# A change to a kernel

A Trainium2 kernel in Tile. Each change is traced through the code before it is run; then its result is given, and at the end why.

## The inputs

From the reference program:

~~~python
kernel_name = 'mk_conv_preact_d4_conv_nchw48_58f7f6'
~~~

The reference program's inputs, by name, type and shape:

~~~text
x: float32 [1, 48, 128, 128]
L0_conv_qkv_w: float32 [144, 48]
L0_conv_dw_w: float32 [144, 1, 3, 3]
L0_conv_proj_w: float32 [48, 48]
L0_conv_temperature: float32 [1, 1, 1]
L1_conv_down_w: float32 [48, 48, 5]
L1_conv_down_b: float32 [48]
L1_conv_right_w: float32 [48, 48, 5]
L1_conv_right_b: float32 [48]
L1_conv_left_w: float32 [48, 48, 5]
L1_conv_left_b: float32 [48]
L2_conv_w_hidden: float32 [288, 48, 1, 1]
L2_conv_b_hidden: float32 [288]
L2_conv_w_dw: float32 [288, 1, 3, 3]
L2_conv_b_dw: float32 [288]
L2_conv_gamma: float32 [96]
L2_conv_beta: float32 [96]
L2_conv_w_out: float32 [48, 96, 1, 1]
L2_conv_b_out: float32 [48]
L3_conv_A_log: float32 [192, 192]
L3_conv_D_param: float32 [192]
L3_conv_W_B: float32 [192, 192]
L3_conv_b_B: float32 [192]
L3_conv_W_C: float32 [192, 192]
L3_conv_b_C: float32 [192]
L3_conv_W_dt: float32 [192, 192]
L3_conv_b_dt: float32 [192]
~~~

## The kernel

This version passes the check below. Parts that the changes do not touch are left out, as marked.

~~~python
from contextlib import ExitStack
import numpy as np
import concourse.bass as bass
import concourse.tile as tile
from concourse import mybir
from concourse._compat import with_exitstack
F32 = mybir.dt.float32
F16 = mybir.dt.float16
AF = mybir.ActivationFunctionType
ALU = mybir.AluOpType
AX = mybir.AxisListType
PSUM = bass.MemoryType.PSUM
C = 48
H = W = 128
N = H * W
CH = 512
GAP = 49
SIGMOID_1 = 0.7310585786300049
class InOrder:
    def __init__(self, tc, engine):
        self.tc, self.engine, self.last = tc, engine, None
    def __getattr__(self, name):
        method = getattr(self.engine, name)
        def issue(*args, **kwargs):
            ins = method(*args, **kwargs).ins
            if self.last is not None:
                self.tc.add_manual_dep(
                    ins,
                    self.last.name,
# ... lines 30 to 34 left out
            self.last = ins
        return issue
def group_stats(nc, pool, psum, const, name="gn_ps"):
# ... lines 38 to 41 left out
    nc.tensor.matmul(pm, lhsT=gmat, rhs=mv[:, 0:1], start=True, stop=True)
    mean = pool.tile([C, 1], F32, name="gn_mean")
    nc.vector.tensor_copy(mean, pm)
    dev = pool.tile([C, 1], F32, name="gn_dev")
    nc.vector.tensor_sub(dev, mv[:, 0:1], mean)
    var = pool.tile([C, 1], F32, name="gn_var")
    nc.vector.scalar_tensor_tensor(var, dev, dev, mv[:, 1:2], ALU.mult, ALU.add)
    pv = psum.tile([C, 1], F32, name=name)
    nc.tensor.matmul(pv, lhsT=gmat, rhs=var, start=True, stop=True)
    std = pool.tile([C, 1], F32, name="gn_std")
    nc.vector.tensor_scalar_add(std, pv, 1e-5)
    nc.scalar.activation(std, std, AF.Sqrt)
    rstd = pool.tile([C, 1], F32, name="gn_rstd")
    nc.vector.reciprocal(rstd, std)
    return mean, rstd
def normalise(nc, out, in_, stats):
    mean, rstd = stats
# ... lines 59 to 75 stand in the diff
    wt = pool.tile([128, 4, cols], F32, name=name)
    nc.scalar.dma_start(wt.rearrange("c t o -> c (t o)"), dw)
    nc.vector.tensor_mul(wt, wt, w1)
    return wt
@with_exitstack
def attention(ctx, tc, xq, other, x1, const, ins):
    nc = tc.nc
    ident, blk, st = const["ident"], const["blk"], const["st"]
    NQ = N // CH
    HALF = N // 2
    kv = ctx.enter_context(tc.tile_pool(name="l0_kv", bufs=1))
    k = other[:, 0:HALF]
    v = other[:, HALF:N].rearrange("p (t c) -> p t c", c=64)
    proj = kv.tile([128, 64 + C], F32, name="proj")
    nc.vector.memset(proj, 0.0)
    for b in (0, 64):
        nc.sync.dma_start(proj[b : b + GAP, 0:C], ins["l0_proj"])
        nc.vector.memset(proj[b + 32 : b + 33, 64:], 1.0)
    temp = kv.tile([128, 1], F32, name="temp")
    nc.sync.dma_start(temp, ins["l0_temp"].to_broadcast([128, 1]))
# ... lines 96 to 100 left out
    with ExitStack() as a:
        act, pe = InOrder(tc, nc.scalar), InOrder(tc, nc.tensor)
        wp = a.enter_context(tc.tile_pool(name="l0_w", bufs=1))
        sp = a.enter_context(tc.tile_pool(name="l0_a", bufs=2))
        ps = a.enter_context(tc.tile_pool(name="l0_aps", bufs=4, space=PSUM))
        ps2 = a.enter_context(tc.tile_pool(name="l0_aps2", bufs=2, space=PSUM))
        ps1 = a.enter_context(tc.tile_pool(name="l0_aps1", bufs=1, space=PSUM))
        wt = packed_weights(nc, wp, "wt", ins["l0_w"], ins["l0_dw"], 192)
        for i in range(NQ):
            nc.vector.bn_stats(st[:, i, :], xq[0:C, i * CH : (i + 1) * CH])
        stats = group_stats(nc, wp, ps2, const, name="pss")
        R = 16
        NB = H // R
        S = W + 2
        bands = [wp.tile([128, R + 2, S], F32, name=f"band{i}") for i in range(2)]
        rests = [wp.tile([128, R, S], F32, name=f"rest{i}") for i in range(2)]
        for t in bands + rests:
            nc.gpsimd.memset(t, 0.0)
        def band(b):
            t, e = bands[b % 2], rests[b % 2]
            first = b * R - 1
            lo, hi = max(first, 0), min(first + R + 2, H)
            normalise(
                nc,
                t[0:C, lo - first : hi - first, 1 : W + 1],
                rows(xq[0:C, lo * W : hi * W]),
                stats,
            )
            if b == NB - 1:
                nc.gpsimd.memset(t[0:C, hi - first : hi - first + 1, :], 0.0)
# ... lines 131 to 135 left out
            flat = t.rearrange("c h w -> c (h w)")
            long = R * S - 2
            for n in range(2):
                for dx in range(3):
                    at = 64 * n + 16 * dx
                    nc.sync.dma_start(
                        e.rearrange("c h w -> c (h w)")[at : at + 16, 0:long],
                        flat[32:C, 2 * S + dx : 2 * S + dx + long],
                    )
            return t, e
        def conv(p, pv, te, y):
            t, e = te
            for n in range(2):
                for dx in range(3):
                    pe.matmul(
                        rows(p[n]),
                        lhsT=wt[:, dx, 0:128],
                        rhs=t[:, y + 4 * n : y + 4 * n + 4, dx : dx + W],
                        start=(dx == 0),
                        stop=False,
                    )
            def rest(out, n, c):
                at = 64 * n
                pe.matmul(
                    rows(out),
                    lhsT=wt[at : at + C, 3, c],
                    rhs=e[at : at + C, y + 4 * n : y + 4 * n + 4, 0:W],
                    start=False,
                    stop=True,
                )
            for n in range(2):
                rest(p[n], n, slice(0, 128))
            half = [pv[64 * n : 64 * n + 64] for n in range(2)]
            for dx in range(3):
                for n in range(2):
                    pe.matmul(
                        rows(half[n]),
                        lhsT=wt[:, dx, 128:192],
                        rhs=t[:, y + 4 * n : y + 4 * n + 4, dx : dx + W],
                        start=(dx == 0),
                        stop=False,
                    )
            for n in range(2):
                rest(half[n], n, slice(128, 192))
        def take(t0, p, pv):
            sqs, psss, nrms = [], [], []
            for n in range(2):
                sqs.append(sp.tile([128, CH], F32, name="sq"))
                act.activation(sqs[n], p[n], AF.Square)
            vt = sp.tile([128, CH], F32, name="vt")
            act.copy(vt, pv)
            for n in range(2):
                psss.append(ps2.tile([128, CH], F32, name="pss"))
                pe.matmul(psss[n], lhsT=blk, rhs=sqs[n], start=True, stop=True)
                nrms.append(sp.tile([128, CH], F32, name="nrm"))
                act.activation(nrms[n], psss[n], AF.Sqrt)
            pt = ps1.tile([128, 4, 2, 64], F32, name="pt")
            for i in range(4):
                pe.transpose(
                    pt[:, i].rearrange("t n c -> t (n c)"), vt[:, i * 128 : (i + 1) * 128], ident
                )
            kb = 64 * (t0 // HALF)
            tk = t0 % HALF
            left = []
            for n in range(2):
                nc.vector.tensor_scalar_max(nrms[n], nrms[n], 1e-12)
                rn = sp.tile([128, CH], F32, name="rn")
                nc.vector.reciprocal(rn, nrms[n])
                q = slice(t0 + n * CH, t0 + (n + 1) * CH)
                nc.vector.scalar_tensor_tensor(
                    xq[0:64, q], p[n][0:64], sgn[0:64], rn[0:64], ALU.mult, ALU.mult
                )
                left.append(q)
                nc.vector.tensor_mul(
                    k[kb : kb + 64, tk + n * CH : tk + (n + 1) * CH], p[n][64:128], rn[64:128]
                )
            nc.vector.tensor_copy(
                v[:, t0 // 128 : t0 // 128 + 8, :].rearrange("t (n i) c -> t i n c", n=2), pt
            )
            nc.gpsimd.memset(k[kb + 32 : kb + 33, tk : tk + 2 * CH], 1.0)
            nc.gpsimd.memset(v[:, t0 // 128 : t0 // 128 + 8, 32:33], 1.0)
            return left
        cur = band(0)
        left = []
        for b in range(NB):
            nxt = band(b + 1) if b + 1 < NB else None
            for y in range(0, R, 8):
                p = [ps.tile([128, CH], F32, name="p") for _ in range(2)]
                pv = ps1.tile([128, CH], F32, name="pv")
                conv(p, pv, cur, y)
                more = take((b * R + y) * W, p, pv)
                for q in left:
                    act.copy(xq[64:128, q], xq[0:64, q])
# ... lines 229 to 235 left out
        attend(tc, xq, k, v, x1, proj, absT, ident, st, ins, shifted=False)
    with near.Else():
        attend(tc, xq, k, v, x1, proj, absT, ident, st, ins, shifted=True)
@with_exitstack
def attend(ctx, tc, xq, k, v, x1, proj, absT, ident, st, ins, shifted):
# ... lines 241 to 246 left out
    ep = ctx.enter_context(tc.tile_pool(name="l0_e", bufs=2 * TOP))
    sp = ctx.enter_context(tc.tile_pool(name="l0_b", bufs=2))
# ... lines 249 to 342 left out
    for c in range(NQ):
        cols = slice(c * CH, (c + 1) * CH)
        if shifted and c + 1 < NQ:
            shift = Shift(c + 1)
        for n, run in enumerate(runs):
            es = [scores(cols, j) for j in run]
# ... lines 349 to 364 left out
            if n == 0:
                acc = ps_1.tile([128, CH], F32, name="acc")
            behind = [(acc, j, e) for j, e in zip(run, es)]
# ... lines 368 to 371 left out
def sweeps(ctx, tc, xq, other, x1, const, ins):
    nc = tc.nc
    pool = ctx.enter_context(tc.tile_pool(name="l1", bufs=1))
    ps1 = ctx.enter_context(tc.tile_pool(name="l1_ps1", bufs=1, space=PSUM))
    ps = ctx.enter_context(tc.tile_pool(name="l1_ps", bufs=2, space=PSUM))
    K = 64 + C
    E = 3
    S = W + 2 * E
    L = W + 1
    w = pool.tile([128, 3, 3, K], F32, name="w")
    nc.sync.dma_start(w, ins["l1_w"])
    wi = pool.tile([128, 3, K], F32, name="wi")
    nc.sync.dma_start(wi, ins["l1_wi"])
# ... lines 385 to 387 left out
    nc.gpsimd.memset(mask[64:128, W : W + 1], 0.0)
    t = other[:, 0 : S * S].rearrange("c (h s) -> c h s", s=S)
    u = xq[:, 0 : W * S].rearrange("c (w s) -> c w s", s=S)
    low, high = slice(0, E - 1), slice(S - E, S)
    def borders(b, lines):
        inside = slice(E - 1, E + W)
        nc.gpsimd.memset(b[32:64, lines, inside], 1.0)
# ... lines 395 to 397 left out
        nc.gpsimd.memset(b[64:K, lines, E + W - 1 : E + W], 0.0)
    borders(t, slice(E, E + H))
# ... lines 400 to 402 left out
    RN = 8
    for r in range(0, H, RN):
        for at, x in ((0, E), (64, E - 1)):
            nc.scalar.activation(
                t[at : at + C, E + r : E + r + RN, x : x + W],
                rows(xq[0:C, r * W : (r + RN) * W]),
# ... lines 409 to 412 left out
    borders(u, slice(0, W))
# ... lines 414 to 418 left out
    for h in range(1, H):
        steps.append((0, row(h), row(h), row(h - 1)))
    for h in range(H - 2, -1, -1):
        steps.append((0, row(h), row((h - 1) % H), row(h + 1)))
    for x in range(1, W):
        steps.append((1, col(x), col(x), col(x - 1)))
    for x in range(W - 2, -1, -1):
        steps.append((2, col(x), col(x), col(x + 1)))
    down, up, right = H - 1, 2 * (H - 1), 3 * (H - 1)
    def begin(n):
        which, _, inp, _ = steps[n]
        p = ps.tile([K, L], F32, name="p")
        nc.tensor.matmul(
            p, lhsT=wi[0:K, which, :], rhs=inp[0:K, E - 1 : E + W], start=True, stop=False
        )
        return p
    def turn(h):
        for at, y in ((0, E + h), (64, E + h - 1)):
            nc.scalar.copy(u[at : at + C, :, y], t[0:C, E + h, E : E + W])
    sums = {}
    for x, width in [(x, 16) for x in range(16, W, 16)] + [(8, 8), (4, 4), (0, 4)]:
        sums[x] = rows(other[0:C, 0:N])[:, :, x : x + width]
    todo, done = [], []
    def stretch():
        xr = todo.pop(0)
        nc.vector.bn_stats(const["st"][:, len(done), :], xr)
        done.append(xr)
    p = begin(0)
    for n, (which, out, inp, state) in enumerate(steps):
# ... lines 448 to 455 left out
        nxt = begin(n + 1) if n + 1 < len(steps) and n + 1 != up else None
        nc.vector.tensor_mul(out[0:K, E - 1 : E + W], p, mask[0:K])
        if n == down:
            turn(H - 1)
        if down <= n < up:
            turn(H - 2 - (n - down))
        if n + 1 == up:
            for r in range(0, N, 2048):
                nc.sync.dma_start(other[0:C, r : r + 2048], x1[:, r : r + 2048])
            nxt = begin(up)
        x = 4 * (H - 1) - 1 - n
        if n >= right and x in sums:
            xr = sums[x]
            nc.gpsimd.tensor_add(
                xr,
                xr,
                u[0:C, x : x + xr.shape[2], E : E + H].rearrange("c w h -> c h w"),
            )
            step = CH // xr.shape[2]
            todo += [xr[:, r : r + step] for r in range(0, H, step)]
        if n % 3 == 0 and len(todo) > 4:
            stretch()
        p = nxt
    while todo:
        stretch()
@with_exitstack
def patch_conv(ctx, tc, xq, other, const, ins):
    nc = tc.nc
# ... lines 484 to 508 stand in the diff
    nc.scalar.dma_start(beta, ins["l2_beta"].to_broadcast([128, C2]))
    wout = wp.tile([C2, C], F32, name="wout")
    nc.sync.dma_start(wout, ins["l2_wout"])
    bout = wp.tile([C, 1], F32, name="bout")
    nc.sync.dma_start(bout, ins["l2_bout"])
    def over_rows(ap):
# ... lines 515 to 591 stand in the diff
        y = sp.tile([128, G, C2], F32, name="y")
        nc.vector.tensor_sub(y, po, over_channels(mu))
        sq = sp.tile([128, G, C2], F32, name="sq")
        nc.scalar.activation(sq, y, AF.Square)
        var = sp.tile([128, G], F32, name="var")
        nc.vector.tensor_reduce(var, sq, AX.X, ALU.add)
        nc.vector.tensor_scalar(var, var, 1.0 / C2, 1e-5, ALU.mult, ALU.add)
        nc.scalar.activation(var, var, AF.Sqrt)
        nc.vector.reciprocal(var, var)
        nc.vector.tensor_mul(y, y, over_channels(var))
        nc.gpsimd.tensor_mul(y, y, over_rows(gamma))
        nc.gpsimd.tensor_add(y, y, over_rows(beta))
        nc.gpsimd.tensor_mul(y, y, qkv.pop(g)[:, :, 2 * C2 :])
        ys[g] = y
    def turn(g):
        y = ys.pop(g)
        pt = ps_o.tile([C2, G, 128], F32, name="po")
        for r in range(G):
            nc.tensor.transpose(pt[:, r, :], y[:, r, :], ident)
        yts[g] = sp.tile([C2, G, 128], F32, name="yt")
        nc.scalar.copy(yts[g], pt)
    def leave(g):
        pw = ps_o.tile([C, CH], F32, name="po")
        nc.tensor.matmul(
            pw, lhsT=wout, rhs=yts.pop(g).rearrange("c r w -> c (r w)"), start=True, stop=True
        )
        xc = xq[0:C, g * CH : (g + 1) * CH]
        nc.vector.scalar_tensor_tensor(xc, pw, bout, xc, ALU.add, ALU.add)
        nc.vector.bn_stats(const["st"][:, g, :], xc)
    NG = H // G
    fill(0)
    fill(RN)
    for g in range(NG + 3):
        if g % (RN // G) == 0 and (g // (RN // G) + 2) * RN < H:
            fill((g // (RN // G) + 2) * RN)
# ... lines 627 to 632 left out
        if g >= 3:
            turn(g - 3)
# ... lines 635 to 638 left out
        if g >= 3:
            leave(g - 3)
# ... lines 641 to 650 left out
def scan(ctx, tc, x3, const, ins, out):
    nc = tc.nc
    act, pe = InOrder(tc, nc.scalar), InOrder(tc, nc.tensor)
    ident = const["ident"]
    so = const["so"]
    C2 = 2 * C
    D = 4 * C
    L = CH
    NP = 2
    LC = NP * L
    NR = 16
    T = N // 4
    NCK = T // LC
    Q = D // 2
    P = 3
    NG = Q // P
    BK = 16
    NB = L // BK // 4
    wp = ctx.enter_context(tc.tile_pool(name="l3_w", bufs=1))
    ap = ctx.enter_context(tc.tile_pool(name="l3_a", bufs=2))
    sp = ctx.enter_context(tc.tile_pool(name="l3_s", bufs=1))
    hp = ctx.enter_context(tc.tile_pool(name="l3_h", bufs=2))
    bp = ctx.enter_context(tc.tile_pool(name="l3_b", bufs=3))
    ep = ctx.enter_context(tc.tile_pool(name="l3_e", bufs=2))
    dram = ctx.enter_context(tc.tile_pool(name="l3_y", bufs=1, space=bass.MemoryType.DRAM))
    dram2 = ctx.enter_context(tc.tile_pool(name="l3_dd", bufs=2, space=bass.MemoryType.DRAM))
    ps_a = ctx.enter_context(tc.tile_pool(name="l3_pa", bufs=2, space=PSUM))
    ps_y = ctx.enter_context(tc.tile_pool(name="l3_py", bufs=2, space=PSUM))
    ps_z = ctx.enter_context(tc.tile_pool(name="l3_pz", bufs=1, space=PSUM))
    ps_p = ctx.enter_context(tc.tile_pool(name="l3_pp", bufs=1, space=PSUM))
    def load(name, shape, eng):
        t = wp.tile(shape, F32, name=name)
        eng.dma_start(t, ins[f"l3_{name}"])
# ... lines 684 to 695 left out
    plus = ident[0:C2, 0:C2]
    minus = wp.tile([C2, C2], F32, name="minus")
    nc.scalar.mul(minus, plus, -1.0)
    sig = wp.tile([128, 128], F32, name="sig")
    nc.scalar.mul(sig, ident, SIGMOID_1)
    cw = wp.tile([128, 3, LC // BK, 2 * BK], F32, name="cw")
    nc.gpsimd.memset(cw, 0.0)
    carry = wp.tile([128, Q, 3], F32, name="carry")
    yd = dram.tile([D, T], F32, name="yd")
    yu = dram.tile([D, T], F32, name="yu")
# ... lines 706 to 708 left out
    def prepare(ci):
# ... lines 710 to 712 left out
        ct = sp.tile([128, 3, LC], F32, name="ct")
        us = []
        steps = []
        def first():
# ... lines 717 to 721 left out
            for part in range(NP):
                us.append(ap.tile([C2, 2, L], F32, name="xn"))
                src = x3[:, part * NR * W : (part + 1) * NR * W].rearrange(
                    "c (i a w) -> a c i w", a=2, w=W
                )
                raw = rows(ct[0:C2, part, :])
                for i in range(2):
                    nc.sync.dma_start(raw[i * C : (i + 1) * C], src[i])
            for part, x in enumerate(us):
                xi = rows(ct[0:C2, part, :]).rearrange("c i (j b) -> c i j b", b=2)
                xo = x.rearrange("c b (i j) -> c i j b", j=64)
                if part == 0:
                    act.activation(
                        xo, xi, AF.Identity, bias=so[:, 1:2], scale=so[:, 0:1]
                    )
                else:
                    nc.vector.tensor_scalar(xo, xi, so[:, 0:1], so[:, 1:2], ALU.mult, ALU.add)
            def both(lhsT, m):
                t = ps_a.tile([128, LC], F32, name="dA")
                for part, x in enumerate(us):
                    for b in range(2):
                        pe.matmul(
                            t[0:m, part * L : (part + 1) * L],
                            lhsT=lhsT(b),
                            rhs=x[:, b, :],
                            start=(b == 0),
                            stop=(b == 1),
                        )
                return t[0:m]
# ... lines 751 to 774 left out
            for b in range(2):
                for part, x in enumerate(us):
                    cols = slice(part * L, (part + 1) * L)
# ... lines 778 to 790 left out
        def accumulator():
            return ps_p.tile([128, L], F32, name="pp")
        def part_steps(part):
            r = {}
            tmp = ct
            cols = slice(part * L, (part + 1) * L)
            at = ci * NP + part
# ... lines 798 to 844 left out
            def total(b):
                def f():
                    r["z", b] = accumulator()
                    terms = (minus, w[:, b]), (plus, e[:, b]), (plus, ln[:, b]), (plus, dd[:, b, 1])
                    for n, (m, t) in enumerate(terms):
# ... lines 850 to 853 left out
            def take(b):
                return lambda: act.copy(dd[:, b, 0, :], r["z", b][0:C2])
# ... lines 856 to 861 left out
            def store():
                for i in range(2):
                    half = slice(i * C, (i + 1) * C)
                    for b in range(2):
                        nc.sync.dma_start(rep_by[i][:, b, :, cols], dd[half, b])
                    nc.sync.dma_start(yu_by[i][:, :, at * L : (at + 1) * L], e[half])
            def take_b(k):
                return lambda: act.activation(
                    bt[:, k, cols], r["b", k], AF.Identity, bias=bb[:, k : k + 1]
# ... lines 871 to 875 left out
            return [
# ... lines 877 to 891 left out
                [take(0), total(1)],
                [take(1)],
                [with_u, b_(0)],
                [take_b(0), b_(1)],
                [store, take_b(1), b_(2)],
                [take_b(2)],
            ]
        def place_c(h, k):
            half = slice(h * 64, (h + 1) * 64)
            return lambda: act.copy(
# ... lines 902 to 910 left out
        else:
            dd0 = sp.tile([C2, 2, 2, L], F32, name="dd")
            steps += part_steps(0) + part_steps(1)
        held = {}
        def project_c(part, k):
            def f():
                held["c"] = accumulator()
                for b in range(2):
                    pe.matmul(
                        held["c"],
                        lhsT=wc[:, b, k, :],
                        rhs=us[part][:, b, :],
# ... lines 923 to 926 left out
        def take_c(part, k):
            return lambda: act.activation(
                ct[:, k, part * L : (part + 1) * L], held["c"], AF.Identity, bias=bc[:, k : k + 1]
            )
        last = []
        for part in range(NP):
            for k in range(3):
                steps.append(last + [project_c(part, k)])
                last = [take_c(part, k)]
        steps.append(last)
        return {"bt": bt, "rep": rep}, steps, placing
    def contract(h, g, ci):
        ys = ep.tile([8, P, NP * NB, BK], F32, name="ys")
# ... lines 940 to 943 left out
        def products(part):
            def f():
                y[part] = ps_y.tile([128, NB * P * BK], F32, name="y")
                for q in range(NB):
                    for k in range(3):
                        for j in range(4):
                            m = (j * NP + part) * NB + q
                            pe.matmul(
                                y[part][
# ... lines 953 to 960 left out
        def hand_on():
            act.copy(carry[:, g * P : (g + 1) * P, :].unsqueeze(3), h[:, :, :, LC - 1 : LC])
        def take(part):
            return lambda: act.copy(ev[:, part], y[part])
        def pick():
# ... lines 966 to 970 left out
                        z[0][32 * half : 32 * half + 8, t * n : (t + 1) * n],
                        lhsT=sel[:, half * HB + t, :],
                        rhs=v[:, :, half * HB + t],
                        start=True,
                        stop=True,
                    )
        def leave(half):
            return lambda: act.copy(
                ys[:, :, :, half * HB : (half + 1) * HB].rearrange("m p q t -> m q p t"),
                z[0][32 * half : 32 * half + 8].rearrange("m (t q p) -> m q p t", t=HB, p=P),
            )
        def store():
            to = yd[g * 2 * P : (g + 1) * 2 * P, ci * LC : (ci + 1) * LC]
            to = to.rearrange("(p f) (j t) -> f j p t", f=2, j=4)
            for f in range(2):
                act.dma_start(to[f], ys[4 * f : 4 * f + 4].rearrange("m p q t -> m p (q t)"))
# ... lines 987 to 996 stand in the diff
            slots.update(finish(g))
        return slots
    def windows(t):
        return t.rearrange("d l -> (d l)").rearrange("(n t e) -> n t e", t=128, e=D)
    ends = []
    def finish(g):
        px = slice(g * CH, (g + 1) * CH)
        def read_u():
            yy, xo = ends[g % 4]
            nc.sync.dma_start(xo, x3[:, px])
            nc.sync.dma_start(yy[:, 1], windows(yu)[g])
        def read_d():
            nc.sync.dma_start(ends[g % 4][0][:, 0], windows(yd)[g])
# ... lines 1010 to 1036 stand in the diff
    for ci in range(NCK):
        r = ready
        if ci:
            steps = []
        for g in range(NG):
            h = hp.tile([128, P, 3, LC], F32, name="h")
            for slot in range(3 * P):
                p, k = divmod(slot, 3)
                i = g * P + p
                if place and (g, slot) in ((0, 6), (0, 7), (0, 8), (1, 0)):
                    place.pop(0)()
                if (g, slot) == (1, 1):
                    while place:
                        place.pop(0)()
                    if ci + 1 == NCK:
                        ct = sp.tile([128, 3, LC], F32, name="ct").rearrange("c k l -> c (k l)")
                        dd = sp.tile([C2, 2, 2, L], F32, name="dd").rearrange(
                            "c b s l -> c (b s) l"
                        )
                        for n in range(4):
                            yy = ct[:, n * 2 * D : (n + 1) * 2 * D]
                            ends.append((yy.rearrange("t (s e) -> t s e", e=D), dd[0:C, n]))
                for f in late.pop(slot, []):
# ... lines 1060 to 1062 left out
                if steps and slot in (3, 8):
                    for f in steps.pop(0):
                        f()
                if k == 0:
                    dt, du = (bp.tile([128, LC], F32, name=n) for n in ("dt", "du"))
                    for n, t in ((1, du), (0, dt)):
                        for f in range(2):
                            nc.sync.dma_start(
                                t[f * 64 : (f + 1) * 64],
                                r["rep"][2 * i + f, n : n + 1].to_broadcast([64, LC]),
                            )
                    for ks in [slice(0, 3)] if ci or i else [slice(n, n + 1) for n in range(3)]:
                        nc.gpsimd.tensor_mul(
                            h[:, p, ks],
                            du.unsqueeze(1).to_broadcast([128, ks.stop - ks.start, LC]),
                            r["bt"][:, ks],
# ... lines 1079 to 1081 left out
                nc.vector.tensor_tensor_scan(
# ... lines 1083 to 1087 left out
                    ALU.add,
# ... lines 1089 to 1092 left out
        while steps:
            for f in steps.pop(0):
# ... lines 1095 to 1101 left out
def tile_kernel(ctx: ExitStack, tc: tile.TileContext, ins: dict, out: bass.AP):
    nc = tc.nc
    cp = ctx.enter_context(tc.tile_pool(name="const", bufs=1))
    dram = ctx.enter_context(tc.tile_pool(name="x3", bufs=1, space=bass.MemoryType.DRAM))
    const = constants_on_chip(tc, cp, ins)
    x1 = dram.tile([C, N], F32, name="x1")
    x3 = dram.tile([C, N], F32, name="x3")
    with ExitStack() as image:
        xp = image.enter_context(tc.tile_pool(name="image", bufs=1))
        xa = xp.tile([128, W * (W + 6)], F32, name="xa")
        xb = xp.tile([128, (H + 6) * (W + 6)], F32, name="xb")
        for i in range(0, N, 2048):
            nc.sync.dma_start(xa[0:C, i : i + 2048], ins["x"][:, i : i + 2048])
        attention(tc, xa, xb, x1, const, ins)
        sweeps(tc, xa, xb, x1, const, ins)
        patch_conv(tc, xb, xa, const, ins)
        image_out(tc, xb, x3, const)
    scan(tc, x3, const, ins, out)
def constants_on_chip(tc, cp, ins):
    nc = tc.nc
    const = {}
    shapes = (("ident", [128, 128]), ("gmat", [C, C]), ("blk", [128, 128]), ("eye2", [C, 2 * C]))
    for name, shape in shapes:
        const[name] = cp.tile(shape, F32, name=name)
        nc.scalar.dma_start(const[name], ins[f"c_{name}"])
    const["so"] = cp.tile([2 * C, 2], F32, name="so")
    const["st"] = cp.tile([C, N // CH, 6], F32, name="st")
    return const
@with_exitstack
def image_out(ctx, tc, xq, x3, const):
    nc = tc.nc
    pool = ctx.enter_context(tc.tile_pool(name="io", bufs=1))
    psum = ctx.enter_context(tc.tile_pool(name="io_ps", bufs=1, space=PSUM))
    for i in range(0, N, 2048):
        nc.sync.dma_start(x3[:, i : i + 2048], xq[0:C, i : i + 2048])
    token_stats(tc, pool, psum, const)
def constants():
    gmat = np.kron(np.eye(C // 3), np.full((3, 3), 1.0 / 3.0))
    blk = np.zeros((128, 128))
    blk[:64, :64] = blk[64:, 64:] = 1.0
# ... lines 1142 to 1158 stand in the diff
    s = np.zeros((4, 2, 16, 16, 2, 4))
    for j in range(4):
        for h in range(2):
            for r in range(16):
                s[j, h, r, r, h, j] = 1.0
    return s.reshape(128, 16, 8)
def layout(i):
    def gapped(a):
        o = np.zeros((a.shape[0], 64), a.dtype)
        o[:, 0:32] = a[:, 0:32]
        o[:, 33:49] = a[:, 32:48]
        return o
    def qkvs(a):
        q, k, v = (gapped(a[:, n * C : (n + 1) * C]) for n in range(3))
        return np.concatenate([q, k, v], 1)
    a = {k: np.asarray(v) for k, v in i.items()}
    o = {"x": a["x"].reshape(C, N)}
    def both(a, at=(0, 64)):
        o = np.zeros((128, a.shape[1]), a.dtype)
        for b in at:
            o[b : b + a.shape[0]] = a
        return o
    def packed(w, dw):
        n = w.shape[0]
        m = 64 - n
        o = np.zeros((2, 128, 4, w.shape[1]), np.float32)
        parts = (0, slice(0, n)), (n, slice(0, m)), (64, slice(0, n)), (64 + n, slice(m, 2 * m))
        for (at, by), first in zip(parts, (0, 6, 3, 6)):
            size = by.stop - by.start
            o[0, at : at + size, 0:3] = w[by, None]
            o[1, at : at + size, 0:3] = dw[None, first : first + 3]
        size = n - 2 * m
        for at in (0, 64):
            for dx in range(3):
                rest = slice(at + dx * size, at + (dx + 1) * size)
                o[0, rest, 3] = w[2 * m :]
                o[1, rest, 3] = dw[6 + dx]
        return o.reshape(2, 128, -1)
    o["l0_w"], o["l0_dw"] = packed(
        qkvs(a["L0_conv_qkv_w"].T), qkvs(a["L0_conv_dw_w"].reshape(3 * C, 9).T)
    )
    o["l0_proj"] = gapped(a["L0_conv_proj_w"]).T[:GAP]
    o["l0_temp"] = a["L0_conv_temperature"].reshape(1, 1)
    sides = ("down", "right", "left")
    K = 64 + C
    o["l1_w"] = np.zeros((128, 3, 3, K), np.float32)
    o["l1_wi"] = np.zeros((128, 3, K), np.float32)
    for n, s in enumerate(sides):
        taps = a[f"L1_conv_{s}_w"].transpose(1, 2, 0)
        for copy, by_output in ((0, slice(0, C)), (1, slice(64, K))):
            for tap in range(5):
                i, odd = divmod(tap + copy, 2)
                at = 64 if odd else 0
                o["l1_w"][at : at + C, n, i, by_output] = taps[:, tap]
            at = 64 * copy
            o["l1_wi"][at : at + C, n, by_output] = np.eye(C)
# ... lines 1215 to 1225 stand in the diff
    o["l2_bout"] = a["L2_conv_b_out"][:, None]
    D = 4 * C
    al = a["L3_conv_A_log"].reshape(D // 2, 2, 3, 64)
    o["l3_a"] = al.transpose(1, 3, 2, 0).reshape(128, 3, D // 2)
    def by_row(v):
        v = v.reshape(C, 2, 2, *v.shape[1:])
        return v.transpose(1, 0, 2, *range(3, v.ndim)).reshape(2 * C, 2, *v.shape[3:])
    def twice(v):
        v = v.reshape(*v.shape[:-1], 3, 1, 64)
        return np.concatenate([v, v], -2).reshape(*v.shape[:-3], 3, 128)
    for s in ("B", "C"):
        o[f"l3_w{s.lower()}"] = twice(by_row(a[f"L3_conv_W_{s}"].T))
        o[f"l3_b{s.lower()}"] = twice(a[f"L3_conv_b_{s}"]).T
    wdt = by_row(a["L3_conv_W_dt"].T)
    wdt = by_row(wdt.reshape(-1, D).T).reshape(2 * C, 2, 2 * C, 2)
    o["l3_wdt"] = wdt.transpose(2, 3, 1, 0)
    o["l3_bdt"] = by_row(a["L3_conv_b_dt"])
    o["l3_dp"] = by_row(a["L3_conv_D_param"])
    return {k: np.ascontiguousarray(v) for k, v in o.items()}
def kernel(**inputs):
# ... lines 1246 to 1248 left out
    arrays, ins = {}, {}
    for name, a in {**layout(inputs), **constants()}.items():
        arrays[f"in_{name}_dram"] = a
        ins[name] = nc.dram_tensor(
# ... lines 1253 to 1255 left out
    with tile.TileContext(nc) as tc:
        tile_kernel(tc, ins, out)
    r = _run(nc, [arrays], core_ids=[0])
    return r.results[0]["out_0_dram"].reshape(1, C, H, W)
~~~

## The check

Each version is built for the chip and then run in the instruction-level simulator with its race detector on. The run must end, and the outputs must be finite and agree with the reference within bounds. A version can fail by a data race, a semaphore race, a deadlock, NaN or inf, wrong values, a read of memory that it has not written, or a refusal by the build. The simulator fills memory that was never written with NaN and refuses most reads of bytes that still belong to an earlier tile. Tile gives a tile its slot at its first write; tiles of one tag take their slots in the order in which the code first writes them, while other ready work may be reordered; a deadlock over slots is found when the kernel is built.

## Change 1, to the kernel above

~~~diff
--- before.py
+++ after.py
@@ -59,17 +59,6 @@
     nc.vector.tensor_scalar(out, in_, mean, rstd, ALU.subtract, ALU.mult)
 def rows(ap, n=W):
     return ap.rearrange("c (r w) -> c r w", w=n)
-def conv_weights(nc, pool, name, w, dw, cols):
-    w1 = pool.tile([128, cols], F32, name="w1")
-    nc.scalar.dma_start(w1, w)
-    wt = pool.tile([128, 6, cols], F32, name=name)
-    n = 3 * cols
-    flat = wt.rearrange("c t o -> c (t o)")
-    nc.scalar.dma_start(flat[0:64, 0:n], dw[:, 0:n].to_broadcast([64, n]))
-    nc.scalar.dma_start(flat[64:128, 0:n], dw[:, n : 2 * n].to_broadcast([64, n]))
-    nc.scalar.dma_start(flat[:, n:], dw[:, 2 * n :].to_broadcast([128, n]))
-    nc.vector.tensor_mul(wt, wt, w1.unsqueeze(1).to_broadcast([128, 6, cols]))
-    return wt
 def packed_weights(nc, pool, name, w, dw, cols):
     w1 = pool.tile([128, 4, cols], F32, name="w1")
     nc.scalar.dma_start(w1.rearrange("c t o -> c (t o)"), w)
@@ -484,25 +473,20 @@
     ident = const["ident"]
     C2, C6 = 2 * C, 6 * C
     G = 4
-    NF = 80
     wp = ctx.enter_context(tc.tile_pool(name="l2_w", bufs=1))
     vp = ctx.enter_context(tc.tile_pool(name="l2_v", bufs=4))
     sp = ctx.enter_context(tc.tile_pool(name="l2_s", bufs=2))
     ps_c = ctx.enter_context(tc.tile_pool(name="l2_pc", bufs=4, space=PSUM))
-    ps_f = ctx.enter_context(tc.tile_pool(name="l2_pf", bufs=2, space=PSUM))
+    ps_f = ctx.enter_context(tc.tile_pool(name="l2_pf", bufs=1, space=PSUM))
     ps_o = ctx.enter_context(tc.tile_pool(name="l2_po", bufs=2, space=PSUM))
-    wt = conv_weights(nc, wp, "wt", ins["l2_w"], ins["l2_dw"], C6)
+    wt = packed_weights(nc, wp, "wt", ins["l2_w"], ins["l2_dw"], C6)
     bdw = wp.tile([128, C6], F32, name="bdw")
     nc.sync.dma_start(bdw, ins["l2_bdw"])
     nc.vector.tensor_add(wt[:, 1, :], wt[:, 1, :], bdw)
-    fre = wp.tile([128, NF], F32, name="fre")
-    nc.sync.dma_start(fre, ins["c_fre"])
-    fim = wp.tile([128, NF], F32, name="fim")
-    nc.sync.dma_start(fim, ins["c_fim"])
-    gre = wp.tile([NF, 128], F32, name="gre")
-    nc.sync.dma_start(gre, ins["c_gre"])
-    gim = wp.tile([NF, 128], F32, name="gim")
-    nc.sync.dma_start(gim, ins["c_gim"])
+    fm = wp.tile([128, 2, 64], F32, name="fm")
+    nc.sync.dma_start(fm.rearrange("p f n -> p (f n)"), ins["c_fm"])
+    gm = wp.tile([128, 2, 64], F32, name="gm")
+    nc.sync.dma_start(gm.rearrange("p f n -> p (f n)"), ins["c_gm"])
     gamma = wp.tile([128, C2], F32, name="gamma")
     nc.scalar.dma_start(gamma, ins["l2_gamma"].to_broadcast([128, C2]))
     beta = wp.tile([128, C2], F32, name="beta")
@@ -515,77 +499,110 @@
         return ap.unsqueeze(1).to_broadcast([128, G, C2])
     def over_channels(ap):
         return ap.unsqueeze(2).to_broadcast([128, G, C2])
-    K2 = 64 + C + 1
-    xp = other[:, 0 : (H + 2) * (W + 2)].rearrange("c (h w) -> c h w", w=W + 2)
-    for at in (0, H + 1):
-        nc.gpsimd.memset(xp[:, at : at + 1, :], 0.0)
+    K1 = C + 1
+    SP = W + 2
+    RN = 16
+    M = 64 - K1
+    KR = 3 * (K1 - 2 * M)
+    xp = other[:, 0 : (H + 2) * SP].rearrange("c (h w) -> c h w", w=SP)
+    nc.gpsimd.memset(xp[:, 0:1, :], 0.0)
+    nc.gpsimd.memset(xp[:, H - 1 : H + 2, :], 0.0)
     for at in (0, W + 1):
         nc.gpsimd.memset(xp[:, 1 : H + 1, at : at + 1], 0.0)
-    nc.gpsimd.memset(xp[64:128, H : H + 1, :], 0.0)
     stats = group_stats(nc, wp, ps_f, const, name="f")
-    RN = 16
+    flat = xp.rearrange("c h w -> c (h w)")
+    rests = [wp.tile([128, RN, SP], F32, name=f"rest{i}") for i in range(3)]
+    def rest(y):
+        return rests[(y + 1) // RN % 3][:, (y + 1) % RN, 0:W]
     def fill(r):
-        for at in (0, 64):
-            up = 1 if at else 0
-            inside = xp[at : at + 64, 1 + r - up : 1 + RN + r - up, 1 : W + 1]
-            nc.gpsimd.memset(inside[32:64], 1.0)
-            normalise(nc, inside[0:C], rows(xq[0:C, r * W : (r + RN) * W]), stats)
-    qkv, kre, kim, prod, ys, yts = {}, {}, {}, {}, {}, {}
+        inside = xp[0:64, 1 + r : 1 + RN + r, 1 : W + 1]
+        nc.gpsimd.memset(inside[32:64], 1.0)
+        normalise(nc, inside[0:C], rows(xq[0:C, r * W : (r + RN) * W]), stats)
+        new = slice(r + 1, r + 1 + RN)
+        nc.sync.dma_start(xp[64 : 64 + K1, r : r + RN, :], xp[0:K1, new, :])
+        lo = max(r - 1, 0)
+        for n in range(2):
+            nc.sync.dma_start(
+                xp[64 * n + K1 : 64 * n + 64, lo : r - 1 + RN, :],
+                xp[M * n : M * n + M, lo + 2 : r + 1 + RN, :],
+            )
+        e = rests[r // RN % 3].rearrange("c h w -> c (h w)")
+        size = KR // 3
+        long = RN * SP - 2
+        for n in range(2):
+            for dx in range(3):
+                at = 64 * n + size * dx
+                nc.sync.dma_start(
+                    e[at : at + size, 0:long],
+                    flat[2 * M : K1, (r + 1) * SP + dx : (r + 1) * SP + dx + long],
+                )
+    qkv, ks, prod, ys, yts = {}, {}, {}, {}, {}
     def convolve(g, half):
         if half == 0:
             qkv[g] = vp.tile([128, G, C6], F32, name="qkv")
         r0 = g * G + 2 * half
         pc = [ps_c.tile([128, C6], F32, name="pc") for _ in range(2)]
+        last = r0 + 2 == H
         for i in range(2):
             for dx in range(3):
                 nc.tensor.matmul(
                     pc[i],
-                    lhsT=xp[0:K2, r0 + i, dx : dx + W],
-                    rhs=wt[0:K2, dx, :],
+                    lhsT=xp[:, r0 + i, dx : dx + W],
+                    rhs=wt[:, dx, :],
                     start=(dx == 0),
-                    stop=False,
-                )
-        for dx in range(3):
-            for i in range(2):
-                at = 64 * i
-                nc.tensor.matmul(
-                    pc[i],
-                    lhsT=xp[at : at + C + 1, r0 + 2, dx : dx + W],
-                    rhs=wt[at : at + C + 1, 3 + dx, :],
-                    start=False,
-                    stop=(dx == 2),
-                )
+                    stop=(dx == 2 and i == 1 and last),
+                )
+        for i in range(1 if last else 2):
+            at = 64 * i
+            nc.tensor.matmul(
+                pc[i],
+                lhsT=rest(r0 + i)[at : at + KR],
+                rhs=wt[at : at + KR, 3, :],
+                start=False,
+                stop=True,
+            )
         for i in range(2):
             nc.scalar.copy(qkv[g][:, 2 * half + i, :], pc[i])
-    def dft(g, f, at):
-        p = ps_f.tile([NF, G, C2], F32, name="f")
-        nc.tensor.matmul(p, lhsT=f, rhs=qkv[g][:, :, at : at + C2], start=True, stop=True)
-        return p
+    def dft(g, at):
+        p = ps_f.tile([128, 2, CH], F32, name="f")
+        for patch in range(2):
+            here = slice(64 * patch, 64 * patch + 64)
+            for part in range(2):
+                nc.tensor.matmul(
+                    p[64 * part : 64 * part + 64, patch, 0 : G * C2].rearrange(
+                        "f (r c) -> f r c", c=C2
+                    ),
+                    lhsT=fm[here, part, :],
+                    rhs=qkv[g][here, :, at : at + C2],
+                    start=True,
+                    stop=True,
+                )
+        return p[:, :, 0 : G * C2]
     def keys(g):
-        pkr, pki = dft(g, fre, C2), dft(g, fim, C2)
-        kre[g] = sp.tile([NF, G, C2], F32, name="kr")
-        nc.scalar.copy(kre[g], pkr)
-        kim[g] = sp.tile([NF, G, C2], F32, name="ki")
-        nc.scalar.copy(kim[g], pki)
+        p = dft(g, C2)
+        ks[g] = [sp.tile([128, 2, G * C2], F32, name=n) for n in ("kn", "kx")]
+        nc.scalar.copy(ks[g][0], p)
+        for part in range(2):
+            here, there = (slice(64 * n, 64 * n + 64) for n in (part, 1 - part))
+            nc.scalar.copy(ks[g][1][here], p[there])
     def queries(g):
-        pqr, pqi = dft(g, fre, 0), dft(g, fim, 0)
-        kr, ki = kre.pop(g), kim.pop(g)
-        re = sp.tile([NF, G, C2], F32, name="re")
-        im = sp.tile([NF, G, C2], F32, name="im")
-        t0 = sp.tile([NF, G, C2], F32, name="t0")
-        t1 = sp.tile([NF, G, C2], F32, name="t1")
-        nc.vector.tensor_mul(re, pqr, kr)
-        nc.vector.tensor_mul(im, pqr, ki)
-        nc.vector.tensor_mul(t0, pqi, ki)
-        nc.vector.tensor_mul(t1, pqi, kr)
-        nc.gpsimd.tensor_sub(re, re, t0)
-        nc.gpsimd.tensor_add(im, im, t1)
-        prod[g] = (re, im)
+        p = dft(g, 0)
+        prod[g] = []
+        for n, k in zip(("p1", "p2"), ks.pop(g)):
+            t = sp.tile([128, 2, G * C2], F32, name=n)
+            nc.vector.tensor_mul(t, p, k)
+            prod[g].append(t)
     def back(g):
-        re, im = prod.pop(g)
         po = ps_o.tile([128, G, C2], F32, name="po")
-        nc.tensor.matmul(po, lhsT=gre, rhs=re, start=True, stop=False)
-        nc.tensor.matmul(po, lhsT=gim, rhs=im, start=False, stop=True)
+        for i, t in enumerate(prod.pop(g)):
+            for patch in range(2):
+                nc.tensor.matmul(
+                    po[64 * patch : 64 * patch + 64].rearrange("p r c -> p (r c)"),
+                    lhsT=gm[:, i, :],
+                    rhs=t[:, patch],
+                    start=(i == 0),
+                    stop=(i == 1),
+                )
         mu = sp.tile([128, G], F32, name="mu")
         nc.vector.tensor_reduce(mu, po, AX.X, ALU.add)
         nc.vector.tensor_scalar_mul(mu, mu, 1.0 / C2)
@@ -987,10 +1004,10 @@
         slots = {
             1: [products(0), products(1)],
             2: [hand_on],
-            5: [take(0)],
-            6: [take(1), pick],
-            8: [leave(0)],
-            9: [leave(1), store],
+            6: [take(0)],
+            7: [take(1), pick],
+            9: [leave(0)],
+            10: [leave(1), store],
         }
         if ci + 1 == NCK:
             slots[2] = []
@@ -1010,27 +1027,42 @@
         pt = {}
         def add():
             yy, xo = ends[g % 4]
-            pt[0] = ps_p.tile([C, CH], F32, name="pp")
-            pe.matmul(pt[0], lhsT=ident[0:C, 0:C], rhs=xo, start=True, stop=False)
-            by = pt[0].rearrange("c (i a j b) -> c a b i j", a=2, b=2, j=64)
+            pt[0] = ps_p.tile([64 + C, 2, 2, 64], F32, name="pp")
+            for b in range(2):
+                pe.matmul(
+                    pt[0][64 * b : 64 * b + C],
+                    lhsT=ident[0:C, 0:C],
+                    rhs=by_column(xo)[:, b],
+                    start=True,
+                    stop=False,
+                )
             for i in (1, 0):
                 values = yy[:, i].rearrange("t (c w) -> t w c", w=4)
-                for w in range(4):
-                    pe.matmul(
-                        by[:, w // 2, w % 2],
-                        lhsT=values[:, w, :],
-                        rhs=sig.rearrange("t (i j) -> t i j", j=64),
-                        start=False,
-                        stop=(i == 0 and w == 3),
-                    )
+                for a in range(2):
+                    for b in range(2):
+                        pe.matmul(
+                            pt[0][64 * b : 64 * b + C, :, a],
+                            lhsT=values[:, 2 * a + b, :],
+                            rhs=sig.rearrange("t (i j) -> t i j", j=64),
+                            start=False,
+                            stop=(i == 0 and a == 1),
+                        )
+        def by_column(t):
+            return t.rearrange("c (r j b) -> c b r j", j=64, b=2)
+        def take_out(b):
+            return lambda: act.copy(
+                by_column(ends[g % 4][1])[:, b],
+                pt[0][64 * b : 64 * b + C].rearrange("c i a j -> c (i a) j"),
+            )
         def write():
             nc.sync.dma_start(out[:, px], ends[g % 4][1])
         return {
             12: [read_u],
-            18: [read_d],
-            22: [add],
-            25: [lambda: act.copy(ends[g % 4][1], pt[0])],
-            32: [write],
+            17: [read_d],
+            18: [add],
+            21: [take_out(0)],
+            22: [take_out(1)],
+            29: [write],
         }
     ready, steps, place = prepare(0)
     late = {}
@@ -1142,17 +1174,21 @@
     p, f = np.arange(64), np.arange(40)
     turn = 2.0 * np.pi / 8.0 * (np.outer(p // 8, f // 5) + np.outer(p % 8, f % 5))
     weight = np.where((f % 5 == 0) | (f % 5 == 4), 1.0, 2.0) / 64.0
-    two = np.eye(2)
+    fm = np.zeros((2, 64, 2, 64))
+    fm[:, :, 0, :40] = np.cos(turn)
+    fm[:, :, 1, :40] = -np.sin(turn)
+    gm = np.zeros((2, 64, 2, 64))
+    gm[0, :40, 0] = (np.cos(turn) * weight).T
+    gm[1, :40, 0] = -gm[0, :40, 0]
+    gm[:, :40, 1] = (-np.sin(turn) * weight).T
     tables = {
         "c_ident": np.eye(128),
         "c_gmat": gmat,
         "c_eye2": np.concatenate([np.eye(C), np.eye(C)], 1),
         "l3_sel": selection(),
         "c_blk": blk,
-        "c_fre": np.kron(two, np.cos(turn)),
-        "c_fim": np.kron(two, -np.sin(turn)),
-        "c_gre": np.kron(two, (np.cos(turn) * weight).T),
-        "c_gim": np.kron(two, (-np.sin(turn) * weight).T),
+        "c_fm": fm.reshape(128, 128),
+        "c_gm": gm.reshape(128, 128),
     }
     return {name: np.ascontiguousarray(t, dtype=np.float32) for name, t in tables.items()}
 def selection():
@@ -1215,11 +1251,11 @@
             o["l1_wi"][C, n, by_output] = a[f"L1_conv_{s}_b"]
         o["l1_wi"][C, n, C] = 1.0
     C6 = 6 * C
-    o["l2_w"] = both(
-        np.concatenate([a["L2_conv_w_hidden"].reshape(C6, C).T, a["L2_conv_b_hidden"][None]], 0)
+    o["l2_w"], o["l2_dw"] = packed(
+        np.concatenate([a["L2_conv_w_hidden"].reshape(C6, C).T, a["L2_conv_b_hidden"][None]], 0),
+        a["L2_conv_w_dw"].reshape(C6, 9).T,
     )
     o["l2_bdw"] = both(a["L2_conv_b_dw"][None], (64 + C,))
-    o["l2_dw"] = a["L2_conv_w_dw"].reshape(C6, 9).T.reshape(1, -1)
     o["l2_gamma"] = a["L2_conv_gamma"][None]
     o["l2_beta"] = a["L2_conv_beta"][None]
     o["l2_wout"] = a["L2_conv_w_out"].reshape(C, 2 * C).T
~~~

### Trace

1. Inventory, in diff order.
 - `conv_weights` is removed, and `patch_conv` now calls `packed_weights` with cols = 288.
 - `ps_f` goes from bufs 2 to 1. `fre/fim/gre/gim` become `fm` and `gm`.
 - The xp padding changes, and three `rest{i}` tiles of [128, 16, 130] appear in `wp`. `fill` gains DMAs into xp partitions 49:64, 64:113 and 113:128, and into the rests.
 - `convolve` uses K = 128 plus one K = 57 matmul.
 - `dft` makes a two-bank tile. `keys` makes `kn`, `kx`; `queries` makes `p1`, `p2`, each [128, 2, 384]. `back` writes two halves.
 - In `scan`, the slots move, and `finish` splits its accumulator over partitions 0:48 and 64:112.
 - The host tables `c_fm`, `c_gm`, `l2_w` and `l2_dw` change.

2. Weights. `packed` gets n = 49, so m = 15 and size = 19. The parts land at partitions 0:49 (taps 0-2), 49:64 (channels 0-14, taps 6-8), 64:113 (taps 3-5) and 113:128 (channels 15-29, taps 6-8). The rest rows are w[30:49], at 64n + 19dx, 57 rows. The kernel has `K1 = C + 1` = 49, `M` = 15, `KR` = 57. These match. `l2_bdw` sits on partition 112 and is added to `wt[:, 1, :]`, which is the ones channel of the centre row and centre column. It closes.

3. PSUM. `ps_c` holds 4 banks, and `ps_f` holds one [128, 2, 512] fp32 tile of 4096 B, so 2 banks. `ps_o` holds 2. The total is 8 of 8, so it fits. In `dft`, patch 0 contracts over partitions 0:64 into bank 0 and patch 1 over 64:128 into bank 1, so different row tiles use different banks, as the PSUM page of the Trainium skill asks. The two parts of one patch write different quadrants, so neither `start=True` clears the other's bits.

4. Is the complex product right? `p` holds [qr; qi], `kn` holds [kr; ki], `kx` holds [ki; kr]. `p1` = [qr·kr; qi·ki] meets [gre; -gre], and `p2` = [qr·ki; qi·kr] meets [gim; gim]. The sum is gre·re + gim·im. Rows 40:64 of each half are zero, because the `fm` columns there are zero. `kx` is filled by two copies, each covering 64 partitions. Correct.

5. `fill`, first trip r = 0. Memset and normalise touch rows 1..16. The shift DMA writes partitions 64:113, rows 0..15, from rows 1..16. The n loop has lo = 0 and writes rows 0..14 from rows 2..16. Middle trip r = 16: the ones go to partitions 32:64, rows 17..32, and the n loop writes rows 15..30. Rows 15 and 16 of partitions 49:64, left at 1.0 by r = 0, are thus replaced.

6. Last trip r = 112. `inside` is rows 113..128, and `nc.gpsimd.memset(inside[32:64], 1.0)` writes partitions 32:64 there. The n loop runs from lo = 111 to r-1+RN = 127 exclusive, rows 111..126. What holds partitions 49:64 in row 127? The early `memset(xp[:, H - 1 : H + 2, :], 0.0)` put zeros there, but the ones memset comes later in code order, and nothing restores row 127. Output row 127 reads `xp[:, 127, dx : dx + W]` with nonzero weights on partitions 49:64, where xp row 129 (zero) is needed. Fifteen channels times three taps add a false term to qkv row 127. This is a finite error in one image row.

7. Rests. Slot for y is (y+1)//16 % 3, filled by r//16 % 3 with xp row r+1+k, so y+2 = r+1+k matches. Fills run about two ahead of use; three buffers cover them, with Tile ordering any reuse. For the last row `range(1 if last else 2)` skips the rest, and the stop flag falls on dx = 2. Each e run is 2078 elements, and the last needed element is 15·130+127 = 2077. All written.

8. SBUF space: three new tiles and doubled product tiles call for a sum, in bytes per partition.
 - Image: xa 128·134·4 = 68608, xb 134·134·4 = 71824. Sum 140432.
 - const: 512 + 192 + 512 + 384 + 8 + 768 = 2376 before padding.
 - l2_w: w1 4·288·4 = 4608, wt 4608, bdw 1152, fm 512, gm 512, gamma 384, beta 384, wout 192, bout 4, rests 3·8320 = 24960. Sum 37316, without the small statistics tiles.
 - l2_v: 4 bufs of 4·288·4 = 4608 give 18432.
 - l2_s: kn, kx, p1, p2 at 3072 each = 12288, y 1536, sq 1536, yt 2048, mu and var 16 each. Sum 17440, times 2 bufs = 34880.
 - Total 140432 + 2376 + 37316 + 18432 + 34880 = 233436.

9. The limit. The SBUF page of the Trainium skill gives 224 KiB = 229376 active bytes, about 208 KiB = 212992 after the descriptor scratch. The total is over by 20444 against the usable figure, and by 4060 even against all physical bytes. Padding and the unseen lines can only add.

10. Could any of this not be live together? `xa` and `xb` live until the `image` stack ends, and patch_conv uses both as `other` and `xq`. The earlier stages' pools are closed, so they are not in the sum. The rests have three distinct names in a bufs = 1 pool, like the bands of `attention`, and all are written and reused. As a cross-check, the old version had w1 1152, wt 6912, tables 1664 and six 1536-byte tiles twice. Against now: +1152 for weights, -640 tables, +24960 rests, +6144 products = +31616. The old total is about 201820, under 212992, consistent with its passing.

11. Scan, briefly. The new `pt[0]` is 256 fp32 per partition, in one bank. The b halves start at partitions 0 and 64, in separate quadrants, so the two starts are independent. Values index 2a + b agrees with the old w // 2, w % 2. `take_out` copies each half into its own columns before `write` at 29. The loop that shifts slots beyond 8 is left out, so its exact carry is not judged.

12. Weighing. Two faults stand: SBUF overflow in patch_conv, certain and met while building, and 1.0 in row 127 of partitions 49:64, which would show only in a run. The overflow comes first. The forecast is that the build refuses the kernel for lack of SBUF space; if a build somehow fitted, wrong values in the last image row would be next.

Verdict before the run: the build refuses it (chance of passing: 4 in 100).

### Result

The version was refused by the build.

~~~text
ValueError: Not enough space for pool "l2_s" with 34.125 kb per partition, max_allocated=0 in MemoryType.SB. There was 13.6875 kb per partition left
  Pool allocated at kernel.py:478
  line 1293, in kernel: tile_kernel(tc, ins, out)
~~~

## Trying a fix

Steps 8 and 9 found this: `l2_s` wants 34.125 kb, 13.6875 are left, so 20.4375 are missing. The three `rest{i}` tiles take 24.375 kb; partitions 64:128 of `xq`, idle here, can hold that data. Step 6's ones in row 127 are mended too.

~~~diff
--- before.py
+++ after.py
@@ -512,10 +512,10 @@
     stats = group_stats(nc, wp, ps_f, const, name="f")
     flat = xp.rearrange("c h w -> c (h w)")
-    rests = [wp.tile([128, RN, SP], F32, name=f"rest{i}") for i in range(3)]
+    rests = xq[:, 0 : H * SP].rearrange("c (h w) -> c h w", w=SP)
     def rest(y):
-        return rests[(y + 1) // RN % 3][:, (y + 1) % RN, 0:W]
+        return rests[:, y + 1, 0:W]
     def fill(r):
         inside = xp[0:64, 1 + r : 1 + RN + r, 1 : W + 1]
-        nc.gpsimd.memset(inside[32:64], 1.0)
+        nc.gpsimd.memset(inside[32:K1], 1.0)
         normalise(nc, inside[0:C], rows(xq[0:C, r * W : (r + RN) * W]), stats)
         new = slice(r + 1, r + 1 + RN)
@@ -527,14 +527,12 @@
                 xp[M * n : M * n + M, lo + 2 : r + 1 + RN, :],
             )
-        e = rests[r // RN % 3].rearrange("c h w -> c (h w)")
         size = KR // 3
         long = RN * SP - 2
-        for n in range(2):
-            for dx in range(3):
-                at = 64 * n + size * dx
-                nc.sync.dma_start(
-                    e[at : at + size, 0:long],
-                    flat[2 * M : K1, (r + 1) * SP + dx : (r + 1) * SP + dx + long],
-                )
+        for dx in range(3):
+            at = 64 + size * dx
+            nc.sync.dma_start(
+                xq[at : at + size, r * SP : r * SP + long],
+                flat[2 * M : K1, (r + 1) * SP + dx : (r + 1) * SP + dx + long],
+            )
     qkv, ks, prod, ys, yts = {}, {}, {}, {}, {}
     def convolve(g, half):
@@ -554,5 +552,5 @@
                 )
         for i in range(1 if last else 2):
-            at = 64 * i
+            at = 64
             nc.tensor.matmul(
                 pc[i],
~~~

Dropping the rests leaves 38.0625 kb for the 34.125 of `l2_s`. Their 128 rows of 130 need 16640 of the 17956 columns of `xb`, on partitions 64:121, clear of the image on 0:48, and no row is reused. Both matmuls now read the copy at 64, whose weights exist. Partitions 49:64 of row 127 keep their zeros. The main risk is `scan`: its new matmul shapes and the left-out slot carry. Chance of passing: 75 in 100.

The patched version passed the check.

The pass shows that the freed space suffices for the check and that the scan's shapes and slots are accepted; the patched version was not run on a chip. The patch cures the fault. It gives up the rest copy at partitions 0:57, so both short matmuls use row group 64 and `wt[0:57, 3, :]` is loaded and scaled but read by no matmul. That partitions 64:128 of `xq` are idle rests in part on left-out lines of the loop; the printed lines of `patch_conv` before the patch touch only `xq[0:C]`. No run tested the `inside[32:K1]` hunk alone, so step 6 is not proven by a failure.

## Why change 1 failed

A pool must fit in what the pools still open leave of each partition, counted in bytes times buffers. The build's message sets the pool's need against what is left per partition, and the SBUF page's roughly 208 KiB usable agrees. Before the change there were no rests, and `l2_s` held six 1536-byte tiles per buffer in place of four of 3072. Step 10's old total of about 201820 therefore fitted.

On a chip. The build refuses this version, so no program exists and nothing reaches a chip.

The trace in hindsight. The forecast was right, with the right cause. Steps 8 and 9 decided it: the excess of 20444 bytes is 484 short of what the message implies, likely in part padding and the small statistics tiles that step 8 set aside.

The refusal settles the space question only. Step 6's ones in row 127 follow from the printed lines, but no run showed them, since the patched version mends them together with the space. Step 11 left the scan's slot carry unjudged because its loop is left out; the patched version keeps those slots, and its pass shows only that the check accepts them.

To carry over. When a change adds or enlarges SBUF tiles, add every open pool in bytes times its buffers against about 208 KiB per partition. When a fill loop copies shifted rows, run its last trip to see whether an earlier memset's value survives in the final row.
